# A change to a kernel

A Trainium2 kernel in raw Bass. Each change is traced through the code before it is run; then its result is given, and at the end why.

## The kernel

This version passes the check below. Parts that the changes do not touch are left out, as marked.

~~~python
import math
import concourse.bass as bass
from concourse import mybir
from contextlib import ExitStack
P = 128
F32 = mybir.dt.float32
BF16 = mybir.dt.bfloat16
I32 = mybir.dt.int32
ALU = mybir.AluOpType
ACT = mybir.ActivationFunctionType
AX = mybir.AxisListType
def gnn_ffn_program(nc, x, src, dst, edge_type, rel_w, h_bias, loop_w, wr, br, w1, b1, w2, b2, out):
    N, D = x.shape
    E = src.shape[0]
    R = rel_w.shape[0]
    H = w1.shape[1]
    KC = D // P
    HC = H // P
    NB = -(-N // P)
    LAST = N - (NB - 1) * P
# ... lines 21 to 25 left out
    J = 3
    EP = 128
    GE = J * EP
    WHOLE_PAIR = J * P
    PAIRS_FULL = E // WHOLE_PAIR
    SLOTS = 8
    RING = 14
    QUAD = 4
    STAGES = 2
    TURNS = (2, 3)
    LAG = 2
    AHEAD = 7
# ... lines 38 to 41 left out
    RAW_BATCH = 4
    RAW_KEPT = 3 * RAW_BATCH
    NG_FULL = E // GE
    NG = -(-E // GE)
    NGT = -(-NG // 8) * 8
    LOAD = 8
    CONSTS = 7
    GT = 5
# ... lines 50 to 52 left out
    OPEN = P + W
    WAIT_CLEAR = 3
    LOOP, LOOP_TAKE, CLOSE, CLEAR, RELATION, ENTER, DEVIATE, NORM = -1, 0, 1, 2, 2, 4, 5, 6
    TURN, TURN_TAKE, UP, GELU, DOWN, LEAVE = 7, 8, 9, 10, 12, 13
    TICKS = NG + LAG + LEAVE
    def closing_group(b):
        share = (b + 1) * P / N
        if share >= 1:
            return NG - 1
        spread = 5 * math.sqrt(E * share * (1 - share))
        return min(NG - 1, math.ceil((share * E + spread) / GE) - 1)
# ... lines 64 to 69 left out
    def raw_tiles(k):
        first = J * RAW_BATCH * k % (J * RAW_KEPT)
        return slice(first, first + J * RAW_BATCH)
    SIDED = sum(sided(g) for g in range(NG))
    closes = [closing_group(b) for b in range(NB)]
# ... lines 75 to 82 stand in the diff
    BANK = 512
    assert NB == NCH * CH and NCH % 2 == 1 and NGT <= GT * P and W * R == P
    ctx = ExitStack()
    with ctx:
        def sb(name, shape, dt=F32):
            return ctx.enter_context(nc.sbuf_tensor(name, shape, dt))
        def sem(name):
            return ctx.enter_context(nc.semaphore(name))
# ... lines 91 to 93 left out
        residual_chunks = residual.rearrange("(c v p) d -> c p v d", p=P, v=CH)
        acc = sb("acc", [P, NB, D])
        messages = sb("messages", [P, RING, J * D])
        rel_sb = sb("rel_sb", [P, KC, R * D])
# ... lines 98 to 104 stand in the diff
        hidden = sb("hidden", [P, HC, P])
        flat = acc[:, :, :].rearrange("p b d -> p (b d)")
        def edge_area(k):
            return flat[:, k * GT * GE:(k + 1) * GT * GE]
        src_s, type_s, dst_s = (edge_area(k).bitcast(I32).rearrange("p (t e) -> p t e", t=GT) for k in range(3))
        src_f, key_s = (edge_area(k).rearrange("p (t e) -> p t e", t=GT) for k in (3, 4))
        window = [GT * GT * GE]
        def window_area(n, dt=F32):
            a = flat[:, window[0]:window[0] + n]
            window[0] += n
            assert window[0] <= (NB - 1) * D
            return a if dt is F32 else a.bitcast(dt)
        gmin_i, block_i, offset_i, parity_i = (window_area(GT, I32) for _ in range(4))
# ... lines 118 to 151 left out
        ident = sb("ident", [P, P])
        iota0 = sb("iota0", [P, P])
        part = sb("part", [P, 1])
# ... lines 155 to 160 left out
        w_all = sb("w_all", [P, NB])
        one_rows = one[:, 0:1].broadcast_to([P, P])
        def areas(of):
            at = [0]
            def take(n, dt=F32):
                a = of[:, at[0]:at[0] + n]
                at[0] += n
                return a if dt is F32 else a.bitcast(dt)
            return take
        general_rows_sb, general_messages = (closed[:, h * KR // 2:(h + 1) * KR // 2, :].rearrange("p k n -> p (k n)")
                                             for h in range(2))
        early = areas(hidden[:, :, :].rearrange("p m n -> p (m n)"))
        edge_src, edge_type_i, edge_dst = (early(J, I32) for _ in range(3))
        edge_type_f, edge_dst_f, shifted = (early(J) for _ in range(3))
        of_relation = early(R)
        block_first = early(NB)
        chunk_stats = early(NB * 6).rearrange("p (c v s) -> p c v s", c=NCH, v=CH)
        chunk_moments = early(NB * 2).rearrange("p (c v s) -> p c v s", c=NCH, v=CH)
        chunk_deviation, chunk_rstd, chunk_shift = (early(NB).rearrange("p (c v) -> p c v", c=NCH) for _ in range(3))
        gmin, gspan = (early(GT) for _ in range(2))
# ... lines 181 to 197 stand in the diff
        consts = sem("consts")
        src_in = sem("src_in")
        edges_in = sem("edges_in")
# ... lines 201 to 257 left out
        ffn_step = sem("ffn_step")
# ... lines 259 to 265 left out
        ffn_done = sem("ffn_done")
# ... lines 267 to 274 left out
        general_shift = sem("general_shift")
        general_onehot = sem("general_onehot")
        general_summed = sem("general_summed")
# ... lines 278 to 286 stand in the diff
        rest = NG_FULL - full_tiles * P
        last_first = (NCH - 1) * CH
        last_whole = (N - last_first * P) // CH
        last_rest = N - last_first * P - last_whole * CH
        def quad(of, q):
            first, past = QUAD * q, min(QUAD * (q + 1), NB)
            return of[first * P:past * P, :].rearrange("(b p) d -> p b d", p=P), past - first
        block = ctx.enter_context(nc.Block())
        @block.sync
        def _(sp):
# ... lines 297 to 318 left out
            sp.dma_start(closed_rows[last_whole:last_whole + 1, 0:last_rest, :],
                         x[N - last_rest:N, :].rearrange("(p v) d -> p v d", p=1)).then_inc(x_last_in, 16)
# ... lines 321 to 448 left out
        def _(act):
# ... lines 450 to 533 left out
            def ffn_activate(b, half):
                if half == 0:
                    if b == 0:
                        act.wait_ge(small_in, 16 * 5)
                    act.wait_ge(ffn_up, b + 2)
                    act.wait_ge(ffn_down, b + 1)
                for m in range(half * HC // 2, (half + 1) * HC // 2):
                    last = nc.scalar.activation(hidden[:, m, :], banks[5 + m // 4][:, m % 4 * P:(m % 4 + 1) * P],
                                                ACT.Gelu_apprx_tanh, bias=b1_col[:, m:m + 1])
                if half == 1:
                    last.then_inc(ffn_gelu, 1)
            for g in range(TICKS):
# ... lines 546 to 568 left out
                if g - TURN_TAKE in closing:
                    b = closing[g - TURN_TAKE]
                    ffn_turn_take(b)
                    if b % QUAD == QUAD - 1 or b == NB - 1:
                        keep_residual(b // QUAD)
                if g - LOOP_TAKE in closing:
                    b = closing[g - LOOP_TAKE]
                    loop_take(b)
                    if b % QUAD == QUAD - 1:
                        load_normed(b // QUAD + 1)
# ... lines 579 to 594 stand in the diff
                pe.sem_inc(s, 1)
            pe.wait_ge(consts, CONSTS)
            def turn_tables(k):
                slab = (src_f, key_s)[k]
                pe.wait_ge((src_first_ready, keys_flat)[k], 1)
                for t in range(GT):
# ... lines 601 to 605 left out
                    for j in range(J):
                        last = nc.tensor.transpose(banks[n % 2][0:EP, j * P:(j + 1) * P], slab[:, t, j * EP:(j + 1) * EP], ident[:, :])
                    last.then_inc(slab_turned, 1)
# ... lines 609 to 612 left out
            nc.tensor.matmul(banks[0][:, 0:1], one_rows, bad[:, :], start=True, stop=True).then_inc(bad_total, 1)
            pe.wait_ge(offsets_ready, 1)
            for t in range(GT):
                last = nc.tensor.matmul(banks[(4, 7)[t // 4]][0:1, t % 4 * P:(t % 4 + 1) * P], offset_f[:, t:t + 1],
                                        ident[:, :], start=True, stop=True)
            last.then_inc(spread, 1)
            pe.wait_ge(tables_ready, 1)
            def general_pair(g):
                for j in range(J):
# ... lines 622 to 624 left out
                    for k in range(KC):
                        last = nc.tensor.transpose(banks[5][:, k * P:(k + 1) * P],
                                                   general_rows_sb[:, j * D + k * P:j * D + (k + 1) * P], ident[:, :])
                    last.then_inc(general_turned, 1)
                    pe.wait_ge(general_t, n + 1)
                    for q in range(4):
                        for k in range(KC):
                            last = nc.tensor.matmul(banks[q][:, :], normed_t[:, k, :], rel_sb[:, k, q * BANK:(q + 1) * BANK],
# ... lines 633 to 636 left out
                with pe.Fori(0, NB) as b:
                    n = g * NB + b
                    pe.wait_ge(general_onehot, n + 1)
                    for j in range(J):
                        last = nc.tensor.matmul(banks[4][:, 0:D], onehot[:, SLOTS - 1, j, :], general_messages[:, j * D:(j + 1) * D],
# ... lines 642 to 648 left out
            def sum_group(g):
# ... lines 650 to 658 left out
                for j in range(J):
# ... lines 660 to 662 left out
                    last = nc.tensor.matmul(banks[g % STAGES][:, 0:D], onehot[0:EP, g % SLOTS, j, :], rows,
                                            start=(j == 0), stop=(j == J - 1))
                last.then_inc(summed, 1)
            def turn_group(g):
# ... lines 667 to 669 left out
                for k in range(KC):
                    last = nc.tensor.transpose(banks[TURNS[g % 2]][:, k * P:(k + 1) * P],
                                               stage[:, g % STAGES, k * P:(k + 1) * P], ident[:, :])
                last.then_inc(turned, 1)
            def loop_turn(b):
# ... lines 675 to 677 left out
                for k in range(KC):
                    last = nc.tensor.transpose(banks[4][:, k * P:(k + 1) * P], normed_x[:, b % QUAD, k * P:(k + 1) * P], ident[:, :])
                last.then_inc(loop_turned, 1)
            def relation_products(b, k):
# ... lines 682 to 690 left out
                last = nc.tensor.matmul(banks[4][:, 0:D], normed_x_t[:, k, :], loop_sb[:, k, :],
                                        start=False, stop=(k == KC - 1))
                if k == KC - 1:
                    last.then_inc(agg_ready, 1)
            def ffn_turn(b):
                pe.wait_ge(ffn_norm, b + 1)
                for k in range(KC):
                    last = nc.tensor.transpose(banks[4][:, k * P:(k + 1) * P], normed[:, k * P:(k + 1) * P], ident[:, :])
                last.then_inc(ffn_turned, 1)
            def ffn_first(b, first=0, past=HC):
                if b == 0 and first == 0:
                    pe.wait_ge(ffn_w_in, 32)
                if first == 0:
                    pe.wait_ge(ffn_norm_t, b + 2)
                    pe.wait_ge(ffn_done, 2 * b + 1)
                for m in range(first, past):
                    for k in range(KC):
                        last = nc.tensor.matmul(banks[5 + m // 4][:, m % 4 * P:(m % 4 + 1) * P],
                                                w1_sb[:, k, m * P:(m + 1) * P], normed_t[:, k, :],
                                                start=(k == 0), stop=(k == KC - 1))
                if past == HC:
                    last.then_inc(ffn_up, 1)
            def ffn_second(b, first=0, past=HC):
                if first == 0:
                    pe.wait_ge(ffn_gelu, b + 2)
                for m in range(first, past):
                    last = nc.tensor.matmul(banks[5][:, 0:D], hidden[:, m, :], w2_sb[:, m, :],
# ... lines 718 to 723 stand in the diff
                if g < NG:
                    sum_group(g)
                for k in range(KC):
# ... lines 727 to 730 left out
                if g - LOOP in closing:
                    loop_turn(closing[g - LOOP])
                if closing.get(g - UP, NB - 1) < NB - 1:
# ... lines 734 to 754 stand in the diff
            count = {}
            for s in (agg_taken, ffn_done):
                dve.sem_inc(s, 1)
            def link(s, ins):
                count[s.name] = count.get(s.name, 0) + 1
                ins.then_inc(s, 1)
                dve.wait_ge(s, count[s.name])
            def moments_of(c):
# ... lines 763 to 765 left out
                dve.sem_inc(wait_carrier, 1)
                for v in range(CH):
                    V.bn_aggr(chunk_moments[:, c, v, :], chunk_stats[:, c, v, :]).then_inc(norm_step, 1)
            def factors_of(c):
# ... lines 770 to 772 left out
                V.scalar_tensor_tensor(chunk_shift[:, c, :], chunk_moments[:, c, :, 0], -1.0, chunk_rstd[:, c, :], ALU.mult, ALU.mult).then_inc(norm_scaled, 1)
            def raw_moments_of(k):
# ... lines 775 to 783 left out
                dve.sem_inc(wait_carrier, 1)
# ... lines 785 to 796 left out
            def index_stage():
# ... lines 798 to 801 left out
                whole = GT - 1
# ... lines 803 to 811 left out
            def ends_stage():
# ... lines 813 to 817 left out
                def past(of, numbers):
# ... lines 819 to 830 left out
            def order_stage():
# ... lines 832 to 836 left out
                dve.sem_inc(bad_ready, 1)
# ... lines 838 to 864 left out
            dve.wait_ge(bad_total, 1)
            row(V.tensor_scalar(regular[:, :], banks[0][:, 0:1], 0.0, None, ALU.is_equal))
            row(V.tensor_scalar(flag_i[:, :], regular[0:1, :], -1.0, 1.0, ALU.mult, ALU.add))
            position_stage()
            raw_factors_of(0)
            dve.sem_inc(tables_ready, 1)
            def build(q):
                u = 2 * q % SLOTS
                built = V.tensor_tensor(onehot[0:EP, u:u + 2, :, :].rearrange("p u j c -> p (u j) c"),
                                        columns[0:EP, :].unsqueeze(1).broadcast_to([EP, 2 * J, P]),
                                        keys[0:EP, 2 * q:2 * q + 2, :].rearrange("p g j -> p (g j)").unsqueeze(2).broadcast_to([EP, 2 * J, P]),
                                        ALU.is_equal)
                if q < 2:
                    built.then_inc(onehot_ready, 1)
            V.tensor_copy(columns, iota0[:, :]).then_inc(columns_ready, 1)
            dve.wait_ge(columns_ready, 1)
            dve.wait_ge(slab_taken, 2 * GT)
            build(0)
            dve.wait_ge(sums_clear, 1)
            flag = dve.value_load(flag_i[0:1, 0:1], min_val=0, max_val=1)
            with dve.If(flag > 0):
                dve.wait_ge(x_first_in, 16)
                dve.wait_ge(x_acc_in, 16 * (NB // QUAD))
                for s in (general_message, general_cast):
                    dve.sem_inc(s, 1)
                def general_pair(g):
# ... lines 891 to 894 left out
                    for j in range(J):
                        n = J * g + j
                        V.tensor_scalar(of_relation[:, :], iota0[:, 0:R], edge_type_f[:, j:j + 1], None, ALU.is_equal).then_inc(general_cast, 1)
                        dve.wait_ge(general_turned, n + 1)
                        V.tensor_copy(normed_t[:, :, :].rearrange("p k n -> p (k n)"), banks[5][:, 0:D]).then_inc(general_t, 1)
                        dve.wait_ge(general_products, n + 1)
                        for r in range(R):
# ... lines 902 to 907 left out
                            else:
                                ins = V.scalar_tensor_tensor(to, product, of_relation[:, r:r + 1], to, ALU.mult, ALU.add)
                            ins.then_inc(general_message if r == R - 1 else general_cast, 1)
                        dve.wait_ge(general_message, n + 2)
                        dve.sem_inc(wait_carrier, 1)
                    with dve.Fori(0, NB) as b:
# ... lines 914 to 918 left out
                        for j in range(J):
                            last = V.tensor_scalar(onehot[:, SLOTS - 1, j, :], iota0[:, :], shifted[:, j:j + 1], None, ALU.is_equal)
# ... lines 921 to 948 left out
            def step(b, n, ins):
                ins.then_inc(ffn_step, 1)
                dve.wait_ge(ffn_step, FFN_STEPS * b + n)
            def ffn_enter(b):
# ... lines 953 to 956 left out
                if b == QUAD:
                    dve.wait_ge(x_acc_in, 16 * (NB // QUAD))
                V.scalar_tensor_tensor(x1[:, :], banks[4][:, 0:D], SCALE, acc[:, b, :], ALU.mult, ALU.add).then_inc(agg_taken, 1)
# ... lines 960 to 962 left out
                V.bn_aggr(moments[:, :], stats[:, :]).then_inc(ffn_step, 1)
            def ffn_normalize(b):
                dve.wait_ge(ffn_step, FFN_STEPS * b + 3)
# ... lines 966 to 968 left out
                V.tensor_scalar(normed[:, :], x1[:, :], moments[:, 0:1], rstd[:, 0:1],
                                ALU.subtract, ALU.mult).then_inc(ffn_norm, 1)
                dve.wait_ge(ffn_norm, b + 1)
                if b and b % QUAD == 0:
                    dve.wait_ge(resid_stored, 16 * (b // QUAD))
                V.tensor_tensor(resid[:, b % QUAD, :], x1[:, :], normed[:, :], ALU.add).then_inc(resid_ready, 1)
                dve.wait_ge(resid_ready, b + 1)
                dve.sem_inc(ffn_step, 1)
                V.tensor_tensor_reduce(out=x1[:, :], in0=normed[:, :], in1=wr_b[:, :], scale=1.0, scalar=0.0,
                                       op0=ALU.mult, op1=ALU.add, accum_out=w_block[:, 0:1]).then_inc(ffn_step, 1)
                dve.wait_ge(ffn_step, FFN_STEPS * b + 6)
                V.tensor_scalar(w_all[:, b:b + 1], w_block[:, 0:1], br_b[:, 0:1], None, ALU.add).then_inc(ffn_step, 1)
            def ffn_leave(b):
                dve.wait_ge(ffn_step, FFN_STEPS * b + 7)
                dve.wait_ge(ffn_down, b + 2)
                V.tensor_tensor(acc[:, b, :], banks[5][:, 0:D], b2_b[:, :], ALU.add).then_inc(ffn_done, 1)
                dve.wait_ge(ffn_done, 2 * b + 2)
# ... lines 986 to 1001 stand in the diff
            raw_factors_of(1)
            build(3)
            for g in range(TICKS):
                n = g - LAG
                if 0 <= n < NG:
                    if n % LOAD == 0:
                        places = load_places(n)
                    add_group(n, places)
                    if n % 2 == 1 and n + AHEAD < NG:
                        build((n + AHEAD) // 2)
                if g == 0:
                    routing_constants()
                if g == 3:
                    raw_moments_of(2)
                if g == 5:
                    raw_factors_of(2)
# ... lines 1018 to 1022 left out
                    carry(closing[g])
                if g - ENTER in closing:
                    ffn_enter(closing[g - ENTER])
                if g - NORM in closing:
# ... lines 1027 to 1079 stand in the diff
                c, v = b // CH, b % CH
                if v == 0:
                    dve.wait_ge(resid_in[c], 16)
                V.scalar_tensor_tensor(acc[:, b, :], acc[:, b, :], keep[:, b:b + 1], residual_rows[c][:, v, :],
                                       ALU.mult, ALU.add).then_inc(output_ready, 1)
# ... lines 1085 to 1102 left out
~~~

## The check

Each version is built for the chip and then run in the instruction-level simulator with its race detector on. The run must end, and the outputs must be finite and agree with the reference within bounds. A version can fail by a data race, a semaphore race, a deadlock, NaN or inf, wrong values, a read of memory that it has not written, or a refusal by the build. The simulator fills memory that was never written with NaN and refuses most reads of bytes that still belong to an earlier tile.

## Change 1, to the kernel above

~~~diff
--- before.py
+++ after.py
@@ -75,8 +75,23 @@
     closed_at = {g: b for b, g in enumerate(closes)}
     closing = {g + LAG: b for b, g in enumerate(closes)}
     assert len(closing) == NB and NG % 2 == 0 and all(closes[b] + LEAVE < closes[b + 2] for b in range(NB - 2))
-    DVE_DIGITS = 10
+    LATE = 4
+    KNOWN = NB - LATE
+    OPEN_NODES = N - KNOWN * P
+    COLUMNS = 2 * LATE
+    DIGITS = 15
+    BYTES = 6
+    PACKED = 4
+    PACKS = -(-KNOWN // PACKED)
     SELECTED = max(1, int(0.5 * N)) - 1
+    TARGETS = (SELECTED - OPEN_NODES, SELECTED)
+    SORT = closes[KNOWN - 1] + LAG + NORM + 1
+    TIES = SORT + 16
+    BETWEEN = SORT + 18
+    PLACES = SORT + 20
+    UNPACK = PLACES + PACKS // 2 + 2
+    INSERT = UNPACK + 2
+    assert OPEN_NODES < SELECTED <= KNOWN * P and closes[NB - 1] + LAG + ENTER > INSERT + COLUMNS - 1
     SCALE = 0.7071067811865476
     EPS = 1e-5
     FFN_STEPS = 7
@@ -98,7 +113,8 @@
         w1_sb = sb("w1_sb", [P, KC, H])
         w2_sb = sb("w2_sb", [P, HC, D])
         gather_rows = sb("gather_rows", [P, NGT, J], I32)
-        keys = sb("keys", [P, NGT, J], BF16)
+        key_tiles = sb("keys", [P, NGT * J], BF16)
+        keys = key_tiles[:, :].rearrange("p (g j) -> p g j", j=J)
         sums = sb("sums", [P, KR, 2 * OPEN])
         closed = sb("closed", [P, KR, P])
         onehot = sb("onehot", [P, SLOTS, J, P])
@@ -181,17 +197,43 @@
         raw_stats = early(RAW_KEPT * J * 6).rearrange("p (t s) -> p t s", s=6)
         raw_moments = early(RAW_KEPT * J * 2).rearrange("p (t s) -> p t s", s=2)
         raw_deviation, raw_rstd, raw_shift = (early(RAW_KEPT * J) for _ in range(3))
-        routing = sb("routing", [P, 15 * NB + P + 5 * 15 + 7 + 9 * NB + NB + 1])
+        sort_area = areas(gather_rows[:, 0:NG - 37, :].rearrange("p g j -> p (g j)").bitcast(F32))
+        compared = sort_area(2 * DIGITS * KNOWN)
+        pack_area = areas(gather_rows[:, 0:NG - 37, :].rearrange("p g j -> p (g j)").bitcast(F32))
+        payload = pack_area(KNOWN * LATE * BYTES // 2).bitcast(BF16).rearrange("p (b h c) -> p b h c", b=KNOWN, h=LATE)
+        key_bytes = pack_area(KNOWN * BYTES).rearrange("p (b c) -> p b c", b=KNOWN)
+        tile_masks = pack_area(KNOWN * LATE).rearrange("p (b h) -> p b h", b=KNOWN)
+        packs = [pack_area(PACKED * P // 2).bitcast(BF16).rearrange("p (b n) -> p b n", b=PACKED) for _ in range(2)]
+        beaten_area = areas(gather_rows[:, 0:NG - 37, :].rearrange("p g j -> p (g j)").bitcast(F32))
+        beaten = beaten_area(COLUMNS * P)
+        row_area = key_tiles[:, 0:(COLUMNS - 2) * P * 2].bitcast(F32)
+        kept_rows = [row_area[:, c * P:(c + 1) * P] for c in range(COLUMNS - 2)]
+        routing = sb("routing", [P, 2 * P + DIGITS * 9 + 16 + 7 * NB + 2 * KNOWN * 5 + 2 * (KNOWN + 1) + 4 * KNOWN + 12 * COLUMNS + LATE * BYTES + 32])
         rt = areas(routing)
-        compared = rt(15 * NB).rearrange("p (d b) -> p d b", d=15)
-        before = rt(P)
-        pick_counts, digits, candidates, reached, enough = (rt(15) for _ in range(5))
-        above_count, floor_, passed, quota, real, pad_key, minus = (rt(1) for _ in range(7))
-        tied, above, key_hi, key_lo, zeros, keep = (rt(NB) for _ in range(6))
+        before, lower = rt(P), rt(P)
+        digits = rt(DIGITS)
+        candidates, pick_counts, reached, enough = (rt(2 * DIGITS).rearrange("p (t d) -> p t d", t=2) for _ in range(4))
+        floors, passed, above_count, targets, quotas = (rt(2) for _ in range(5))
+        real, pad_weight = (rt(1) for _ in range(2))
+        key_hi, key_lo, node_no, keep = (rt(NB) for _ in range(4))
         key_i, sign_i, half_i = (rt(NB, I32) for _ in range(3))
-        tie_base = rt(NB + 1)
+        lows, tied, above, totals, ranked = (rt(2 * KNOWN).rearrange("p (t b) -> p t b", t=2) for _ in range(5))
+        bases = rt(2 * (KNOWN + 1)).rearrange("p (t b) -> p t b", t=2)
+        zeros, between, place = (rt(KNOWN) for _ in range(3))
+        place_i = rt(KNOWN, I32)
+        pieces = rt(LATE * BYTES).rearrange("p (h c) -> p h c", h=LATE)
+        weights = rt(COLUMNS)
+        weight_bits = weights.bitcast(I32)
+        column_i, column_sign = (rt(COLUMNS, I32) for _ in range(2))
+        parts_of = rt(3 * COLUMNS).rearrange("p (k c) -> p k c", k=3)
+        chosen = rt(3 * COLUMNS).rearrange("p (k c) -> p k c", k=3)
+        rank, more, picked_one = (rt(COLUMNS) for _ in range(3))
+        last_parts, last_one = rt(3), rt(3)
         banks = [ctx.enter_context(nc.psum_tensor(f"bank{i}", [P, BANK], F32)) for i in range(8)]
         columns = banks[7][:, 0:P]
+        exchange = banks[7][:, P:BANK]
+        packed_out = banks[7][:, BANK - LATE * BYTES:BANK]
+        turned_rows = [banks[7][:, P * (1 + c % 3):P * (2 + c % 3)] for c in range(COLUMNS)]
         pads_set = sem("pads_set")
         acc_pad_set = sem("acc_pad_set")
         node_pad_set = sem("node_pad_set")
@@ -278,9 +320,12 @@
         general_added = sem("general_added")
         pick_step = sem("pick_step")
         counts_in = sem("counts_in")
-        candidates_ready = sem("candidates_ready")
-        signs_in = sem("signs_in")
         counts_out = sem("counts_out")
+        pack_ready = sem("pack_ready")
+        pack_summed = sem("pack_summed")
+        weights_ready = sem("weights_ready")
+        row_turned = sem("row_turned")
+        inserted = sem("inserted")
         output_ready = sem("output_ready")
         written = sem("written")
         full_tiles = NG_FULL // P
@@ -579,16 +624,8 @@
                 for half in range(2):
                     if closing.get(g - GELU - half, NB - 1) < NB - 1:
                         ffn_activate(closing[g - GELU - half], half)
-            def digit_signs(r, keys):
-                act.wait_ge(candidates_ready, r + 1)
-                for d in range(DVE_DIGITS, 15):
-                    last = nc.scalar.activation(compared[:, d, :], keys, ACT.Sign, bias=candidates[:, d:d + 1], scale=-1.0,
-                                                accum_out=pick_counts[:, d:d + 1])
-                last.then_inc(signs_in, 1)
-            for r in range(8):
-                digit_signs(r, (key_hi, key_lo)[r // 4][:, :])
-                if r in (4, 5):
-                    ffn_activate(NB - 1, r - 4)
+            for half in range(2):
+                ffn_activate(NB - 1, half)
         @block.tensor
         def _(pe):
             for s in (ffn_turned, ffn_up, ffn_down, agg_ready):
@@ -718,6 +755,46 @@
                                             start=(m == 0), stop=(m == HC - 1))
                 if past == HC:
                     last.then_inc(ffn_down, 1)
+            def total_counts(r):
+                pe.wait_ge(counts_in, r + 1)
+                nc.tensor.matmul(exchange[:, 0:2 * DIGITS], one_rows, pick_counts.rearrange("p t d -> p (t d)"),
+                                 start=True, stop=True).then_inc(counts_out, 1)
+            def prefix(k, of, n, at):
+                pe.wait_ge(counts_in, k + 1)
+                nc.tensor.matmul(exchange[:, at:at + n], one_rows, of, start=True, stop=True)
+                return nc.tensor.matmul(exchange[:, at + n:at + 2 * n], before[:, :], of, start=True, stop=True)
+            def sum_pack(n):
+                pe.wait_ge(pack_ready, n + 1)
+                for b in range(PACKED * n, min(PACKED * (n + 1), KNOWN)):
+                    last = nc.tensor.matmul(packed_out, packs[n % 2][:, b % PACKED, :], payload[:, b, :, :].rearrange("p h c -> p (h c)"),
+                                            start=(b == 0), stop=(b == KNOWN - 1))
+                last.then_inc(pack_summed, 1)
+            def turn_row(c):
+                if c >= 3:
+                    pe.wait_ge(inserted, c - 2)
+                nc.tensor.transpose(turned_rows[c], weights[:, c:c + 1].broadcast_to([P, P]), ident[:, :]).then_inc(row_turned, 1)
+            def select_known(g):
+                if SORT < g < TIES and (g - SORT) % 2 == 1:
+                    total_counts((g - SORT) // 2)
+                if g == TIES + 1:
+                    prefix(8, tied.rearrange("p t b -> p (t b)"), 2 * KNOWN, 2)
+                    nc.tensor.matmul(exchange[:, 0:2], one_rows, above_count, start=True, stop=True).then_inc(counts_out, 1)
+                if g == BETWEEN + 1:
+                    prefix(9, between, KNOWN, 0).then_inc(counts_out, 1)
+                if PLACES < g < UNPACK:
+                    for n in (2 * (g - PLACES) - 2, 2 * (g - PLACES) - 1):
+                        if n < PACKS:
+                            sum_pack(n)
+                if g == INSERT - 1:
+                    pe.wait_ge(weights_ready, 1)
+                    for c in range(3):
+                        turn_row(c)
+                if g == INSERT + 2:
+                    for c in range(3, 6):
+                        turn_row(c)
+                if g == INSERT + 5:
+                    pe.wait_ge(weights_ready, 2)
+                    turn_row(6)
             for g in range(TICKS):
                 if LAG <= g < NG + LAG:
                     turn_group(g - LAG)
@@ -734,21 +811,13 @@
                     ffn_first(closing[g - UP])
                 if closing.get(g - DOWN, NB - 1) < NB - 1:
                     ffn_second(closing[g - DOWN])
-            for r in range(8):
-                if 1 <= r < 5:
-                    ffn_first(NB - 1, (r - 1) * HC // 4, r * HC // 4)
-                elif r >= 6:
-                    ffn_second(NB - 1, (r - 6) * HC // 4, (r - 5) * HC // 4)
-                pe.wait_ge(counts_in, r + 1)
-                nc.tensor.matmul(banks[0][:, 0:DVE_DIGITS], one_rows, pick_counts[:, 0:DVE_DIGITS], start=True, stop=True)
-                pe.wait_ge(signs_in, r + 1)
-                nc.tensor.matmul(banks[0][:, DVE_DIGITS:15], minus[:, 0:1].broadcast_to([P, P]), pick_counts[:, DVE_DIGITS:15],
-                                 start=True, stop=True).then_inc(counts_out, 1)
-            pe.wait_ge(counts_in, 9)
-            nc.tensor.matmul(banks[0][:, 0:1], one_rows, above_count[:, :], start=True, stop=True)
-            nc.tensor.matmul(banks[1][:, 0:NB], one_rows, tied[:, :], start=True, stop=True)
-            nc.tensor.matmul(banks[2][:, 0:NB], before[:, :], tied[:, :], start=True, stop=True).then_inc(counts_out, 1)
-            ffn_second(NB - 1, HC // 2, HC)
+                select_known(g)
+            pe.wait_ge(weights_ready, 3)
+            turn_row(COLUMNS - 1)
+            pe.wait_ge(counts_in, 11)
+            nc.tensor.matmul(exchange[:, 2 * P:2 * P + 3], one_rows, last_parts, start=True, stop=True).then_inc(counts_out, 1)
+            ffn_first(NB - 1)
+            ffn_second(NB - 1)
         @block.vector
         def _(dve):
             V = nc.vector
@@ -986,16 +1055,175 @@
                 V.tensor_scalar(acc[:, b, :], acc[:, b, :], w_all[:, b:b + 1],
                                 None, ALU.mult).then_inc(ffn_done, 1)
             def routing_constants():
-                link(pick_step, V.tensor_scalar(before[:, :], iota0[:, :], part[:, 0:1], None, ALU.is_gt))
-                link(pick_step, V.memset(zeros[:, :], 0.0))
-                link(pick_step, V.tensor_scalar(real[:, :], part[:, :], float(LAST), None, ALU.is_lt))
-                link(pick_step, V.tensor_scalar(pad_key[:, :], real[:, :], 40000.0, -40000.0, ALU.mult, ALU.add))
-                link(pick_step, V.tensor_scalar(digits[:, :], iota0[:, 0:15], 1.0, None, ALU.add))
-                link(pick_step, V.memset(tie_base[:, 0:1], 0.0))
-                link(pick_step, V.memset(floor_[:, :], -32768.5))
-                link(pick_step, V.memset(minus[:, :], -1.0))
-                link(pick_step, V.memset(enough[:, 0:DVE_DIGITS], float(SELECTED)))
-                link(pick_step, V.memset(enough[:, DVE_DIGITS:15], float(2 * SELECTED - P * NB)))
+                for k in range(2):
+                    V.memset(enough[:, k, :], float(TARGETS[k])).then_inc(pick_step, 1)
+                    V.memset(targets[:, k:k + 1], float(TARGETS[k])).then_inc(pick_step, 1)
+                    V.memset(bases[:, k, 0:1], 0.0).then_inc(pick_step, 1)
+                count[pick_step.name] = count.get(pick_step.name, 0) + 6
+                link(pick_step, V.tensor_scalar(before, iota0[:, :], part[:, 0:1], None, ALU.is_gt))
+                link(pick_step, V.tensor_scalar(lower, iota0[:, :], part[:, 0:1], None, ALU.is_lt))
+                link(pick_step, V.memset(zeros, 0.0))
+                link(pick_step, V.tensor_scalar(real, part[:, :], float(LAST), None, ALU.is_lt))
+                link(pick_step, V.tensor_scalar(pad_weight, real, 3.0e38, -3.0e38, ALU.mult, ALU.add))
+                link(pick_step, V.tensor_scalar(digits, iota0[:, 0:DIGITS], 1.0, None, ALU.add))
+                link(pick_step, V.tensor_scalar(node_no, iota0[:, 0:NB], float(P), part[:, 0:1], ALU.mult, ALU.add))
+                for c in range(LATE):
+                    link(pick_step, V.tensor_copy(parts_of[:, 2, LATE + c:LATE + c + 1], node_no[:, KNOWN + c:KNOWN + c + 1]))
+            def keys_of(first, past):
+                bits = w_all[:, first:past].bitcast(I32)
+                sign, key, half = sign_i[:, first:past], key_i[:, first:past], half_i[:, first:past]
+                link(pick_step, V.tensor_scalar(sign, bits, 31, 0x7FFFFFFF, ALU.arith_shift_right, ALU.bitwise_and))
+                link(pick_step, V.tensor_tensor(key, bits, sign, ALU.bitwise_xor))
+                link(pick_step, V.tensor_scalar(half, key, 16, None, ALU.arith_shift_right))
+                link(pick_step, V.tensor_copy(key_hi[:, first:past], half))
+                link(pick_step, V.tensor_scalar(half, key, 0xFFFF, None, ALU.bitwise_and))
+                link(pick_step, V.tensor_copy(key_lo[:, first:past], half))
+            def ask(r):
+                step = float(1 << (12 - 4 * (r % 4)))
+                link(pick_step, V.scalar_tensor_tensor(candidates, digits.unsqueeze(1).broadcast_to([P, 2, DIGITS]), step,
+                                                       floors.unsqueeze(2).broadcast_to([P, 2, DIGITS]), ALU.mult, ALU.add))
+                for t in range(2):
+                    of = key_hi[:, 0:KNOWN] if r < 4 else lows[:, t, :]
+                    n = t * DIGITS * KNOWN
+                    last = V.tensor_tensor(compared[:, n:n + DIGITS * KNOWN].rearrange("p (d b) -> p d b", d=DIGITS),
+                                           of.unsqueeze(1).broadcast_to([P, DIGITS, KNOWN]),
+                                           candidates[:, t, :].unsqueeze(2).broadcast_to([P, DIGITS, KNOWN]), ALU.is_ge)
+                    last.then_inc(pick_step, 1)
+                count[pick_step.name] += 2
+                dve.wait_ge(pick_step, count[pick_step.name])
+                V.tensor_reduce(pick_counts.rearrange("p t d -> p (t d)"), compared.rearrange("p (d b) -> p d b", b=KNOWN),
+                                AX.X, ALU.add).then_inc(counts_in, 1)
+            def answer(r):
+                step = float(1 << (12 - 4 * (r % 4)))
+                dve.wait_ge(counts_out, r + 1)
+                link(pick_step, V.tensor_tensor(reached.rearrange("p t d -> p (t d)"), exchange[:, 0:2 * DIGITS],
+                                                enough.rearrange("p t d -> p (t d)"), ALU.is_ge))
+                link(pick_step, V.tensor_reduce(passed, reached, AX.X, ALU.add))
+                link(pick_step, V.scalar_tensor_tensor(floors, passed, step, floors, ALU.mult, ALU.add))
+            def low_halves():
+                link(pick_step, V.tensor_scalar(floors, floors, 0.5, None, ALU.add))
+                high, low = key_hi[:, 0:KNOWN], key_lo[:, 0:KNOWN]
+                for t in range(2):
+                    link(pick_step, V.tensor_scalar(tied[:, t, :], high, floors[:, t:t + 1], None, ALU.is_equal))
+                    link(pick_step, V.tensor_scalar(above[:, t, :], high, floors[:, t:t + 1], 65537.0, ALU.is_gt, ALU.mult))
+                    link(pick_step, V.scalar_tensor_tensor(lows[:, t, :], low, 1.0, tied[:, t, :], ALU.add, ALU.mult))
+                link(pick_step, V.tensor_tensor(lows, lows, above, ALU.add))
+                link(pick_step, V.tensor_scalar(lows, lows, -1.0, None, ALU.add))
+                link(pick_step, V.memset(floors, -0.5))
+            def ties():
+                link(pick_step, V.tensor_scalar(floors, floors, 0.5, None, ALU.add))
+                for t in range(2):
+                    link(pick_step, V.tensor_scalar(above[:, t, :], lows[:, t, :], floors[:, t:t + 1], None, ALU.is_gt))
+                    link(pick_step, V.tensor_scalar(tied[:, t, :], lows[:, t, :], floors[:, t:t + 1], None, ALU.is_equal))
+                V.tensor_reduce(above_count, above, AX.X, ALU.add).then_inc(counts_in, 1)
+            def in_between():
+                dve.wait_ge(counts_out, 9)
+                link(pick_step, V.scalar_tensor_tensor(quotas, exchange[:, 0:2], -1.0, targets, ALU.mult, ALU.add))
+                link(pick_step, V.tensor_copy(totals.rearrange("p t b -> p (t b)"), exchange[:, 2:2 + 2 * KNOWN]))
+                for t in range(2):
+                    link(pick_step, V.tensor_tensor_scan(bases[:, t, 1:KNOWN + 1], totals[:, t, :], zeros, 0.0, ALU.add, ALU.add))
+                link(pick_step, V.tensor_tensor(ranked, exchange[:, 2 + 2 * KNOWN:2 + 4 * KNOWN].rearrange("p (t b) -> p t b", t=2),
+                                                bases[:, :, 0:KNOWN], ALU.add))
+                for t in range(2):
+                    link(pick_step, V.scalar_tensor_tensor(ranked[:, t, :], ranked[:, t, :], quotas[:, t:t + 1], tied[:, t, :], ALU.is_lt, ALU.mult))
+                link(pick_step, V.tensor_tensor(ranked, ranked, above, ALU.add))
+                V.tensor_tensor(between, ranked[:, 1, :], ranked[:, 0, :], ALU.subtract).then_inc(counts_in, 1)
+                for c in range(4):
+                    link(pick_step, V.tensor_scalar(half_i[:, 0:KNOWN], key_i[:, 0:KNOWN], 24 - 8 * c, 0xFF, ALU.arith_shift_right, ALU.bitwise_and))
+                    link(pick_step, V.tensor_copy(key_bytes[:, :, c], half_i[:, 0:KNOWN]))
+                link(pick_step, V.tensor_copy(key_bytes[:, :, 4], iota0[:, 0:KNOWN]))
+                link(pick_step, V.tensor_scalar(key_bytes[:, :, 5], zeros, part[:, 0:1], None, ALU.add))
+            def places_of():
+                dve.wait_ge(counts_out, 10)
+                link(pick_step, V.tensor_copy(totals[:, 0, :], exchange[:, 0:KNOWN]))
+                link(pick_step, V.tensor_tensor_scan(bases[:, 0, 1:KNOWN + 1], totals[:, 0, :], zeros, 0.0, ALU.add, ALU.add))
+                link(pick_step, V.tensor_tensor(place, exchange[:, KNOWN:2 * KNOWN], bases[:, 0, 0:KNOWN], ALU.add))
+                link(pick_step, V.tensor_copy(place_i, place))
+                link(pick_step, V.tensor_scalar(half_i[:, 0:KNOWN], place_i, 7, None, ALU.logical_shift_right))
+                link(pick_step, V.tensor_copy(totals[:, 1, :], half_i[:, 0:KNOWN]))
+                link(pick_step, V.tensor_scalar(half_i[:, 0:KNOWN], place_i, P - 1, None, ALU.bitwise_and))
+                link(pick_step, V.tensor_copy(place, half_i[:, 0:KNOWN]))
+                link(pick_step, V.scalar_tensor_tensor(place, place, 1.0, between, ALU.add, ALU.mult))
+                link(pick_step, V.tensor_scalar(place, place, -1.0, None, ALU.add))
+                for h in range(LATE):
+                    link(pick_step, V.tensor_scalar(tile_masks[:, :, h], totals[:, 1, :], float(h), None, ALU.is_equal))
+                link(pick_step, V.tensor_tensor(payload, tile_masks.unsqueeze(3).broadcast_to([P, KNOWN, LATE, BYTES]),
+                                                key_bytes.unsqueeze(2).broadcast_to([P, KNOWN, LATE, BYTES]), ALU.mult))
+            def build_pack(n):
+                b, past = PACKED * n, min(PACKED * (n + 1), KNOWN)
+                if n >= 2:
+                    dve.wait_ge(pack_summed, n - 1)
+                V.tensor_tensor(packs[n % 2][:, 0:past - b, :], columns.unsqueeze(1).broadcast_to([P, past - b, P]),
+                                place[:, b:past].unsqueeze(2).broadcast_to([P, past - b, P]), ALU.is_equal).then_inc(pack_ready, 1)
+            def unpack():
+                dve.wait_ge(pack_summed, PACKS)
+                early = slice(0, LATE)
+                link(pick_step, V.tensor_copy(pieces.rearrange("p h c -> p (h c)"), packed_out))
+                link(pick_step, V.scalar_tensor_tensor(parts_of[:, 0, early], pieces[:, :, 0], 256.0, pieces[:, :, 1], ALU.mult, ALU.add))
+                link(pick_step, V.scalar_tensor_tensor(parts_of[:, 1, early], pieces[:, :, 2], 256.0, pieces[:, :, 3], ALU.mult, ALU.add))
+                link(pick_step, V.scalar_tensor_tensor(parts_of[:, 2, early], pieces[:, :, 4], float(P), pieces[:, :, 5], ALU.mult, ALU.add))
+                link(pick_step, V.tensor_copy(column_i[:, early], parts_of[:, 0, early]))
+                link(pick_step, V.tensor_copy(column_sign[:, early], parts_of[:, 1, early]))
+                link(pick_step, V.tensor_scalar(column_i[:, early], column_i[:, early], 16, None, ALU.logical_shift_left))
+                link(pick_step, V.tensor_tensor(column_i[:, early], column_i[:, early], column_sign[:, early], ALU.bitwise_or))
+                link(pick_step, V.tensor_scalar(column_sign[:, early], column_i[:, early], 16, None, ALU.arith_shift_right))
+                link(pick_step, V.tensor_copy(parts_of[:, 0, early], column_sign[:, early]))
+                link(pick_step, V.tensor_scalar(column_sign[:, early], column_i[:, early], 31, 0x7FFFFFFF, ALU.arith_shift_right, ALU.bitwise_and))
+                link(pick_step, V.tensor_tensor(weight_bits[:, early], column_i[:, early], column_sign[:, early], ALU.bitwise_xor))
+                last = weights[:, LATE - 1:LATE]
+                link(pick_step, V.tensor_scalar(last, last, real, pad_weight, ALU.mult, ALU.add))
+                dve.wait_ge(ffn_step, FFN_STEPS * (KNOWN + 2))
+                V.tensor_copy(weights[:, LATE:LATE + 2], w_all[:, KNOWN:KNOWN + 2]).then_inc(weights_ready, 1)
+            def insert(c):
+                dve.wait_ge(row_turned, c + 1)
+                row_c = turned_rows[c]
+                if c < COLUMNS - 2:
+                    link(pick_step, V.tensor_copy(kept_rows[c], row_c))
+                if c:
+                    whole = beaten[:, 0:c * P]
+                    link(pick_step, V.tensor_tensor(whole.rearrange("p (c n) -> p c n", c=c), row_c.unsqueeze(1).broadcast_to([P, c, P]),
+                                                    weights[:, 0:c].unsqueeze(2).broadcast_to([P, c, P]), ALU.is_gt))
+                    link(pick_step, V.tensor_reduce(more[:, 0:c], whole.rearrange("p (c n) -> p c n", c=c), AX.X, ALU.add))
+                    link(pick_step, V.tensor_tensor(rank[:, 0:c], rank[:, 0:c], more[:, 0:c], ALU.add))
+                    n = min(c, COLUMNS - 2) * P
+                    link(pick_step, V.tensor_scalar(beaten[:, 0:n], row_area[:, 0:n], weights[:, c:c + 1], None, ALU.is_ge))
+                if c == COLUMNS - 1:
+                    link(pick_step, V.tensor_scalar(beaten[:, (c - 1) * P:c * P], turned_rows[c - 1], weights[:, c:c + 1], None, ALU.is_ge))
+                own = beaten[:, c * P:(c + 1) * P]
+                link(pick_step, V.scalar_tensor_tensor(own, row_c, weights[:, c:c + 1], lower, ALU.is_equal, ALU.mult))
+                link(pick_step, V.scalar_tensor_tensor(own, row_c, weights[:, c:c + 1], own, ALU.is_gt, ALU.add))
+                link(pick_step, V.tensor_reduce(rank[:, c:c + 1], beaten[:, 0:(c + 1) * P], AX.X, ALU.add))
+                dve.sem_inc(inserted, 1)
+            def select_known(g):
+                if g == SORT:
+                    dve.wait_ge(ffn_step, FFN_STEPS * KNOWN)
+                    keys_of(0, KNOWN)
+                    link(pick_step, V.memset(floors, -32768.5))
+                    ask(0)
+                if SORT < g <= TIES and (g - SORT) % 2 == 0:
+                    r = (g - SORT) // 2
+                    answer(r - 1)
+                    if r == 4:
+                        low_halves()
+                    if r < 8:
+                        ask(r)
+                    else:
+                        ties()
+                if g == BETWEEN:
+                    in_between()
+                if g == PLACES:
+                    places_of()
+                if PLACES <= g < UNPACK - 1:
+                    for n in (2 * (g - PLACES), 2 * (g - PLACES) + 1):
+                        if n < PACKS:
+                            build_pack(n)
+                if g == UNPACK:
+                    unpack()
+                if INSERT <= g < INSERT + 7:
+                    insert(g - INSERT)
+                if g == INSERT + 4:
+                    dve.wait_ge(ffn_step, FFN_STEPS * (NB - 1))
+                    V.tensor_copy(weights[:, COLUMNS - 2:COLUMNS - 1], w_all[:, NB - 2:NB - 1]).then_inc(weights_ready, 1)
             build(1)
             raw_moments_of(1)
             build(2)
@@ -1027,53 +1255,26 @@
                     ffn_normalize(closing[g - NORM])
                 if closing.get(g - LEAVE, NB - 1) < NB - 2:
                     ffn_leave(closing[g - LEAVE])
+                select_known(g)
             dve.wait_ge(ffn_step, FFN_STEPS * NB)
-            w_bits = w_all[:, :].bitcast(I32)
-            link(pick_step, V.tensor_scalar(sign_i[:, :], w_bits, 31, 0x7FFFFFFF, ALU.arith_shift_right, ALU.bitwise_and))
-            link(pick_step, V.tensor_tensor(key_i[:, :], w_bits, sign_i[:, :], ALU.bitwise_xor))
-            link(pick_step, V.tensor_scalar(half_i[:, :], key_i[:, :], 16, None, ALU.arith_shift_right))
-            link(pick_step, V.tensor_copy(key_hi[:, :], half_i[:, :]))
-            link(pick_step, V.tensor_scalar(half_i[:, :], key_i[:, :], 0xFFFF, None, ALU.bitwise_and))
-            link(pick_step, V.tensor_copy(key_lo[:, :], half_i[:, :]))
-            link(pick_step, V.tensor_scalar(key_hi[:, NB - 1:NB], key_hi[:, NB - 1:NB], real[:, 0:1], pad_key[:, 0:1], ALU.mult, ALU.add))
-            def radix_round(r, keys, shift):
-                V.tensor_scalar(candidates[:, :], digits[:, :], float(1 << shift), floor_[:, 0:1], ALU.mult, ALU.add).then_inc(candidates_ready, 1)
-                dve.wait_ge(candidates_ready, r + 1)
-                link(pick_step, V.tensor_tensor(compared[:, 0:DVE_DIGITS, :], keys.unsqueeze(1).broadcast_to([P, DVE_DIGITS, NB]),
-                                                candidates[:, 0:DVE_DIGITS].unsqueeze(2).broadcast_to([P, DVE_DIGITS, NB]), ALU.is_ge))
-                V.tensor_reduce(pick_counts[:, 0:DVE_DIGITS], compared[:, 0:DVE_DIGITS, :], AX.X, ALU.add).then_inc(counts_in, 1)
-                if r == 0:
+            V.tensor_scalar(weights[:, COLUMNS - 1:COLUMNS], w_all[:, NB - 1:NB], real, pad_weight, ALU.mult, ALU.add).then_inc(weights_ready, 1)
+            keys_of(KNOWN, NB)
+            link(pick_step, V.tensor_copy(parts_of[:, 0, LATE:COLUMNS], key_hi[:, KNOWN:NB]))
+            link(pick_step, V.tensor_copy(parts_of[:, 1, LATE:COLUMNS], key_lo[:, KNOWN:NB]))
+            insert(COLUMNS - 1)
+            link(pick_step, V.tensor_scalar(picked_one, rank, float(OPEN_NODES - 1), None, ALU.is_equal))
+            link(pick_step, V.tensor_tensor(chosen, parts_of, picked_one.unsqueeze(1).broadcast_to([P, 3, COLUMNS]), ALU.mult))
+            V.tensor_reduce(last_parts, chosen, AX.X, ALU.add).then_inc(counts_in, 1)
+            dve.wait_ge(counts_out, 11)
+            link(pick_step, V.tensor_copy(last_one, exchange[:, 2 * P:2 * P + 3]))
+            link(pick_step, V.tensor_scalar(keep, node_no, last_one[:, 2:3], None, ALU.is_le))
+            link(pick_step, V.scalar_tensor_tensor(keep, key_lo, last_one[:, 1:2], keep, ALU.is_equal, ALU.mult))
+            link(pick_step, V.scalar_tensor_tensor(keep, key_lo, last_one[:, 1:2], keep, ALU.is_gt, ALU.add))
+            link(pick_step, V.scalar_tensor_tensor(keep, key_hi, last_one[:, 0:1], keep, ALU.is_equal, ALU.mult))
+            link(pick_step, V.scalar_tensor_tensor(keep, key_hi, last_one[:, 0:1], keep, ALU.is_gt, ALU.add))
+            for b in range(NB):
+                if b == QUAD:
                     ffn_leave(NB - 2)
-                dve.wait_ge(counts_out, r + 1)
-                link(pick_step, V.tensor_tensor(reached[:, :], banks[0][:, 0:15], enough[:, :], ALU.is_ge))
-                link(pick_step, V.tensor_reduce(passed[:, :], reached[:, :], AX.X, ALU.add))
-                link(pick_step, V.scalar_tensor_tensor(floor_[:, :], passed[:, :], float(1 << shift), floor_[:, :], ALU.mult, ALU.add))
-            for r in range(4):
-                radix_round(r, key_hi[:, :], 12 - 4 * r)
-            link(pick_step, V.tensor_scalar(floor_[:, :], floor_[:, :], 0.5, None, ALU.add))
-            link(pick_step, V.tensor_scalar(above[:, :], key_hi[:, :], floor_[:, 0:1], 65536.0, ALU.is_gt, ALU.mult))
-            link(pick_step, V.tensor_scalar(tied[:, :], key_hi[:, :], floor_[:, 0:1], None, ALU.is_equal))
-            link(pick_step, V.tensor_scalar(key_lo[:, :], key_lo[:, :], 1.0, None, ALU.add))
-            link(pick_step, V.tensor_tensor(key_lo[:, :], key_lo[:, :], tied[:, :], ALU.mult))
-            link(pick_step, V.tensor_tensor(key_lo[:, :], key_lo[:, :], above[:, :], ALU.add))
-            link(pick_step, V.tensor_scalar(key_lo[:, :], key_lo[:, :], -1.0, None, ALU.add))
-            link(pick_step, V.memset(floor_[:, :], -0.5))
-            for r in range(4):
-                radix_round(4 + r, key_lo[:, :], 12 - 4 * r)
-            link(pick_step, V.tensor_scalar(floor_[:, :], floor_[:, :], 0.5, None, ALU.add))
-            link(pick_step, V.tensor_scalar(above[:, :], key_lo[:, :], floor_[:, 0:1], None, ALU.is_gt))
-            link(pick_step, V.tensor_scalar(tied[:, :], key_lo[:, :], floor_[:, 0:1], None, ALU.is_equal))
-            V.tensor_reduce(above_count[:, :], above[:, :], AX.X, ALU.add).then_inc(counts_in, 1)
-            dve.wait_ge(counts_out, 9)
-            link(pick_step, V.tensor_scalar(quota[:, :], banks[0][:, 0:1], -1.0, float(SELECTED), ALU.mult, ALU.add))
-            link(pick_step, V.tensor_copy(key_hi[:, :], banks[1][:, 0:NB]))
-            link(pick_step, V.tensor_tensor_scan(tie_base[:, 1:NB + 1], key_hi[:, :], zeros[:, :], 0.0, ALU.add, ALU.add))
-            link(pick_step, V.tensor_tensor(keep[:, :], banks[2][:, 0:NB], tie_base[:, 0:NB], ALU.add))
-            link(pick_step, V.tensor_scalar(keep[:, :], keep[:, :], quota[:, 0:1], None, ALU.is_lt))
-            link(pick_step, V.tensor_tensor(keep[:, :], keep[:, :], tied[:, :], ALU.mult))
-            link(pick_step, V.tensor_tensor(keep[:, :], keep[:, :], above[:, :], ALU.add))
-            dve.wait_ge(ffn_done, 2 * NB - 1)
-            for b in range(NB):
                 if b == NB - 1:
                     ffn_leave(b)
                     dve.wait_ge(ffn_done, 2 * NB + 1)
~~~

### Trace

Step 1. Hunks in order.
- Constants: LATE, KNOWN, SORT, TIES, BETWEEN, PLACES, UNPACK, INSERT and an assert replace `DVE_DIGITS`.
- `keys` becomes a view of `key_tiles`.
- `compared`, `payload`, `packs` and `beaten` overlay `gather_rows`; `kept_rows` overlays `key_tiles`; `routing` is resized; `exchange`, `packed_out` and `turned_rows` are views of `banks[7]` beside `columns`.
- Semaphores: `pack_ready`, `pack_summed`, `weights_ready`, `row_turned`, `inserted` come in; `candidates_ready`, `signs_in` go.
- ACT: the sign rounds go; `ffn_activate(NB - 1, half)` runs after the loop.
- PE: `select_known(g)` inside the loop, then a short tail.
- DVE: constants, `select_known`, a new tail; `ffn_leave(NB - 2)` moves to `b == QUAD`; `dve.wait_ge(ffn_done, 2 * NB - 1)` goes.

Step 2. Is `routing` large enough? `before, lower` take 2P. `digits` and four 2·15 arrays take 15 + 120 = 135 = 9·DIGITS. Five pairs and two singles take 12 of 16. Seven NB arrays, ten KNOWN, 2(KNOWN+1) and four KNOWN match their terms. `pieces` is 24 = LATE·BYTES. `weights` 8, `column_i`/`column_sign` 16, `parts_of` 24, `chosen` 24 and the rank trio 24 make 96 = 12·COLUMNS. The last 6 fit in 32. It fits.

Step 3. Do the count semaphores match? `ask(r)` raises `counts_in` to r+1 at SORT+2r. `total_counts(r)` at SORT+2r+1 waits for r+1 and raises `counts_out`. `answer(r)` waits for r+1 at SORT+2r+2. First r=0: 1,1. Middle r=4: 5,5. Last r=7: 8,8. `ties` gives 9, and `prefix(8)` waits for 9. `between` gives 10, and the tail gives 11 on both. These close with one producer each.

Step 4. Are the columns of the row exchange consistent? `turned_rows[c]` sits at P·(1 + c % 3). Rows 0..7 take slots 0,1,2,0,1,2,0,1. `turn_row(c)` waits `inserted` ≥ c−2, so row 3 overwrites slot 0 only after insert(0). Row 6 is still in slot 0 when insert(7) reads `turned_rows[c - 1]`. The final `exchange[:, 2 * P:2 * P + 3]` falls in slot 2, whose row 5 has been inserted by then. By byte addresses this holds.

Step 5. By bank it needs a second look. `columns = banks[7][:, 0:P]` is read by DVE in `build` and `build_pack`; the new PE outputs are in the same bank and all 128 partitions. The Trainium skill's PSUM page says two engines on one bank × quadrant at once raise a collision even at disjoint columns, and that ordering must be by bank × quadrant, not address. In the earlier code, after `spread`, no printed PE write lands in bank 7; the exchange used banks 0 to 2.

Step 6. Does something order `sum_pack` against `build_pack`? DVE at PLACES builds packs 0 and 1 (`pack_ready` 1, 2). PE at PLACES+1 runs `sum_pack(0)` then `sum_pack(1)`, writing `packed_out` in bank 7. DVE at PLACES+1 runs `build_pack(2)`:
`dve.wait_ge(pack_summed, n - 1)` with n=2 waits for 1, which is pack 0 alone. It then reads `columns.unsqueeze(1)` in bank 7. `sum_pack(1)` waits only for `pack_ready` 2, already given. Four PE writes to bank 7 can run while DVE reads bank 7. For pack 3 the wait is for 2, which covers pack 1, but `sum_pack(2)` may start once `pack_ready` is 3, during `build_pack(3)`. Every later trip has the same form. Even the start shows it: `build_pack(1)` waits for nothing, and `sum_pack(0)` needs only `pack_ready` 1, though PE's position in its tick may delay it. No semaphore orders the pair; the double buffering of `packs` is what allows the overlap.

Step 7. The same question for the rows. PE issues rows 0..2 together. `insert(0)` waits for `row_turned` 1 and reads `turned_rows[0]`. `turn_row(3)` starts at `inserted` 1 while insert(1) reads slot 1. These two are unordered within one bank.

Step 8. For `total_counts`, `build` on the odd ticks may lie beside it. Whether `add_group` orders that pair depends on the parity of SORT and on left-out waits, so this stays open and is not needed.

Step 9. The removed `dve.wait_ge(ffn_done, 2 * NB - 1)`: which read did it guard? `ffn_leave(NB - 2)` ends with a write of `acc[:, NB-2, :]` that brings `ffn_done` to 2·(NB−2)+3 = 2NB−1. The loop at b = NB−2 reads `acc[:, b, :]`. The next printed DVE wait on `ffn_done` is inside `ffn_leave(NB - 1)`, at b = NB−1, later. Earlier blocks are covered by the following leave's wait for 2b+2; block NB−2 has no such cover. Intervening instructions make stale data unlikely on a chip, but the skill says a same-engine read after write needs a semaphore, and none of the printed lines gives one.

Step 10. Can DVE wait for itself? `unpack` waits for 7·(KNOWN+2), which needs `ffn_normalize(KNOWN + 1)` by tick UNPACK. At INSERT+4 DVE waits for 7·(NB−1), needing closes[NB−2] + 8 ≤ INSERT + 4. The assert bounds closes[NB−1] only. N and E are not printed, so a hang at these waits is possible but unproved. The build assert itself is likewise unsettled.

Step 11. Operands and the tail. `build_pack` and `insert` take one PSUM tensor each, which is legal. `rank[:, c]` is written by insert(c)'s reduce before insert(c+1) adds to it. `payload` holds bytes up to 255, exact in BF16. In the tail, `ffn_first(NB - 1)` waits for `ffn_done` 2NB−1, given by DVE at b == QUAD, whose `ffn_down` comes from `ffn_second(NB - 2)` in the loop. No cycle appears there.

Step 12. Weighing. The bank 7 overlap between `sum_pack(n - 1)` and `build_pack(n)` lacks ordering whatever the sizes are, and the row inserts repeat it. The unguarded read of `acc[:, NB-2]` comes later. The self-wait in step 10 depends on unseen sizes and ranks behind. The forecast is a data race, first as a PSUM bank conflict on bank 7.

Verdict before the run: it fails with a data race (chance of passing: 17 in 100).

### Result

The version failed with a data race.

~~~text
PsumBankConflict: PSUM bank conflict (core 0): PE WRITE(bank7) and the earlier DVE READ(bank7) both use PSUM bank 7, partitions 0-31, and nothing orders them: the earlier instruction is DVE instruction #1828 and engine PE is only synchronized with DVE instructions through #1827.
Prior Instruction I-31907 : DVE TensorTensor out=[dt.bfloat16@gather_rows_set+2492:[[3264, 128], [1, 512]]] in=[dt.float32@bank7_set:[[512, 128], [0, 4], [1, 128]], dt.float32@routing_set+1382:[[1624, 128], [1, 4], [0, 128]]] op=AluOpType.is_equal  update:S[pack_ready]++1
Current Instruction I-25285 :  PE Matmult wait:S[pack_ready]>=1 out=[dt.float32@bank7_set+488:[[512, 128], [1, 24]]] in=[dt.bfloat16@gather_rows_set:[[3264, 128], [1, 24]], dt.bfloat16@gather_rows_set+1980:[[3264, 128], [1, 128]]] start_tensor_calc=True stop_tensor_calc=False tile_size=(128, 128) tile_position=(0, 0) 
~~~

## Trying a fix

Step 6 found this: DVE #1828 is `build_pack(1)` (`packs[1]`, offset 2492), reading `columns` in bank 7; `sum_pack(0)` waits only for `pack_ready` 1 and writes column 488. `build` shares the slip, as does step 7; step 9's read of `acc` lacks a wait too. Packs need an SBUF `iota0`; rows need whole-batch waits.

~~~diff
--- before.py
+++ after.py
@@ -772,5 +772,5 @@
             def turn_row(c):
                 if c >= 3:
-                    pe.wait_ge(inserted, c - 2)
+                    pe.wait_ge(inserted, 3 if c < 6 else c)
                 nc.tensor.transpose(turned_rows[c], weights[:, c:c + 1].broadcast_to([P, P]), ident[:, :]).then_inc(row_turned, 1)
             def select_known(g):
@@ -941,5 +941,5 @@
                 u = 2 * q % SLOTS
                 built = V.tensor_tensor(onehot[0:EP, u:u + 2, :, :].rearrange("p u j c -> p (u j) c"),
-                                        columns[0:EP, :].unsqueeze(1).broadcast_to([EP, 2 * J, P]),
+                                        iota0[0:EP, :].unsqueeze(1).broadcast_to([EP, 2 * J, P]),
                                         keys[0:EP, 2 * q:2 * q + 2, :].rearrange("p g j -> p (g j)").unsqueeze(2).broadcast_to([EP, 2 * J, P]),
                                         ALU.is_equal)
@@ -1154,5 +1154,5 @@
                 if n >= 2:
                     dve.wait_ge(pack_summed, n - 1)
-                V.tensor_tensor(packs[n % 2][:, 0:past - b, :], columns.unsqueeze(1).broadcast_to([P, past - b, P]),
+                V.tensor_tensor(packs[n % 2][:, 0:past - b, :], iota0[:, :].unsqueeze(1).broadcast_to([P, past - b, P]),
                                 place[:, b:past].unsqueeze(2).broadcast_to([P, past - b, P]), ALU.is_equal).then_inc(pack_ready, 1)
             def unpack():
@@ -1176,5 +1176,5 @@
                 V.tensor_copy(weights[:, LATE:LATE + 2], w_all[:, KNOWN:KNOWN + 2]).then_inc(weights_ready, 1)
             def insert(c):
-                dve.wait_ge(row_turned, c + 1)
+                dve.wait_ge(row_turned, 3 * (c // 3 + 1) if c < 6 else c + 1)
                 row_c = turned_rows[c]
                 if c < COLUMNS - 2:
@@ -1276,4 +1276,5 @@
                 if b == QUAD:
                     ffn_leave(NB - 2)
+                    dve.wait_ge(ffn_done, 2 * NB - 1)
                 if b == NB - 1:
                     ffn_leave(b)
~~~

Both builds now read `iota0`, so packs cannot meet them in bank 7. Rows go in batches 0 to 2, 3 to 5, then 6 and 7 singly: each batch is written before its inserts read, and the next waits for them. The added waits ask only for earlier work, so no cycle appears. `ffn_done` reaches 2·NB − 1 before the late `acc` read. The risk is the never-run unpack and ranking, and left-out lines that touch bank 7. Chance of passing: 72 in 100.

The patched version passed the check.

The run confirms the patches together: the build, the output comparison and the race detector's checks all pass in the simulator, though nothing was run on a chip. It does not test the `build`, row or `ffn_done` edits alone. The patch cures the fault by taking the printed DVE reads of `columns` out of bank 7. It gives up turning a row while any earlier row is being inserted, and leaves the copy into `columns` with no printed reader.

## Why change 1 failed

The rule that decides the case is on the Trainium skill's PSUM page: two engines in one bank and quadrant need ordering, disjoint columns or not. Before the change `build` read `columns` too, but the counts went to banks 0 to 2 and no printed PE write reached bank 7 after `spread`.

A chip is harmed too when the two overlap: the page gives `PSUM_COLLISION`, status 1004 and wrong read data.

The trace in hindsight. Step 6 decided it: its line "`build_pack(1)` waits for nothing, and `sum_pack(0)` needs only `pack_ready` 1" fits the reported pair.

Step 7's `turn_row(3)` pair and step 9 hold by the printed waits, and the patched version orders both places, but no run isolates either.

Step 10's doubt about the build assert closes, since the failing version was built and run. The patched version leaves its two self-waits as they were and ends, so they do not hang at these sizes. Step 8 rested on unseen lines and sizes; with `build` reading `iota0`, the patched version no longer depends on its answer.

To carry over. When a change puts new PE outputs into a PSUM bank that another engine also uses, list every access by that engine, whether to a constant or to other columns. Find a wait, or a chain of waits, that orders each pair sharing a bank and quadrant, or move one side to another bank or to SBUF; a double buffer in SBUF does not order the shared bank.
